# A change to a kernel

A Trainium2 kernel in raw Bass. Each change is traced through the code before it is run; then its result is given, and at the end why.

## The inputs

From the reference program:

~~~python
kernel_name = 'mk_gnn_resnorm_d1_gnn_r64_507f1e'
_drawn_inputs = setup_inputs
def setup_inputs(seed: int=0):
    np.random.seed(seed)
    _w = jnp.asarray
    def _rec_inputs():
        import jax
        import jax.numpy as jnp
        _gk = jax.random.key(seed)
        x = -0.0003713 + 1 * jax.random.normal(jax.random.fold_in(_gk, 1), (50000, 256), jnp.float32)
        src = jax.random.randint(jax.random.fold_in(_gk, 2), (12500,), 0, 50000, jnp.int32)
        dst = jnp.minimum((50000 * jax.random.uniform(jax.random.fold_in(_gk, 3), (12500,)) ** 2.0).astype(jnp.int32), 49999)
        _o = jnp.argsort(dst, stable=True)
        src = src[_o]
        dst = dst[_o]
        edge_type_8 = jax.random.randint(jax.random.fold_in(_gk, 12), (12500,), 0, 8, jnp.int32)
        return (x, src, dst, edge_type_8)
    x, src, dst, edge_type_8 = _rec_inputs()
    def _L0_gnn_setup():
        import jax, jax.numpy as jnp
        import numpy as np
        N_NODES = 50000
        N_EDGES = 12500
        IN_FEAT = 256
        OUT_FEAT = 256
        NUM_RELS = 8
        ALPHA = 0.5
        key = jax.random.key(seed)
        k1, k2, k3, k4, k5, k6 = jax.random.split(key, 6)
        x = jax.random.normal(k1, (N_NODES, IN_FEAT), dtype=jnp.float32)
        edge_index = jax.random.randint(k2, (2, N_EDGES), 0, N_NODES, dtype=jnp.int64)
        edge_type = jax.random.randint(k3, (N_EDGES,), 0, NUM_RELS, dtype=jnp.int64)
        gain = float(np.sqrt(2.0))
        lim_w = gain * float(np.sqrt(6.0 / (IN_FEAT + OUT_FEAT)))
        weight = jax.random.uniform(k4, (NUM_RELS, IN_FEAT, OUT_FEAT), dtype=jnp.float32, minval=-lim_w, maxval=lim_w)
        loop_weight = jax.random.uniform(k5, (IN_FEAT, OUT_FEAT), dtype=jnp.float32, minval=-lim_w, maxval=lim_w)
        h_bias = jnp.zeros((OUT_FEAT,), dtype=jnp.float32)
        return {'edge_index': edge_index, 'x': x, 'edge_type': edge_type, 'weight': weight, 'h_bias': h_bias, 'loop_weight': loop_weight}
    _L0_gnn_all = _L0_gnn_setup()
    _L0_gnn_in = {k: v for k, v in _L0_gnn_all.items() if k in ('weight', 'h_bias', 'loop_weight')}
    del _L0_gnn_all
    return {'x': x, 'src': src, 'dst': dst, 'edge_type_8': edge_type_8, 'L0_gnn_weight': _L0_gnn_in['weight'], 'L0_gnn_h_bias': _L0_gnn_in['h_bias'], 'L0_gnn_loop_weight': _L0_gnn_in['loop_weight']}
def setup_inputs(seed=0):
    import zlib
    import numpy as np
    out = dict(_drawn_inputs(seed))
    spreads = {'L0_gnn_h_bias': (0.0, 0.1)}
    factors = {}
    for name, (base, spread) in spreads.items():
        noise = np.random.default_rng([zlib.crc32(name.encode()), seed]).standard_normal(out[name].shape)
        drawn = base * np.exp(spread * noise) if base else spread * noise
        out[name] = jnp.asarray(drawn.astype(out[name].dtype))
    for name, factor in factors.items():
        out[name] = (out[name] * factor).astype(out[name].dtype)
    return out
~~~

## The kernel

This version passes the check below. Parts that the changes do not touch are left out, as marked.

~~~python
from contextlib import ExitStack
import numpy as np
import concourse.bass as bass
from concourse import mybir
ALU = mybir.AluOpType
ACT = mybir.ActivationFunctionType
F32 = mybir.dt.float32
F32R = mybir.dt.float32r
I32 = mybir.dt.int32
AX_X = mybir.AxisListType.X
P = 128
SKIP = 1 << 20
EPS = 1e-5
RUN = P - 1
XT_RING = 2
Y_RING = 4
BLOCK_RING = 4
LATE = 3
ROWS_RING = 4
FIX_RING = 8
FIRST = 8
DENSE = 4
class Phase:
    def __init__(self, kinds, n, before):
        self.kinds, self.n, self.size = kinds, n, len(kinds)
        self.before = dict(before)
    def after(self):
        return {k: v + self.n * self.kinds.count(k) for k, v in self.before.items()}
class Pair:
    def __init__(self, phases, at, s, j):
        self.phases, self.at, self.s, self.j = phases, at, s, j
        self.phase = phases[at]
        self.kind = self.phase.kinds[j]
        self.looped = not isinstance(s, int)
    def count(self, kinds):
        ph = self.phase
        fixed = sum(ph.before[k] + ph.kinds[:self.j].count(k) for k in kinds)
        per = sum(ph.kinds.count(k) for k in kinds)
        return self.s * per + fixed
    def fixed(self, kinds):
        ph = self.phase
        mine = sum(ph.before[k] + ph.kinds[:self.j].count(k) for k in kinds)
        return mine if self.looped else mine + self.s * sum(ph.kinds.count(k) for k in kinds)
    def turns(self, kinds, ring):
        ph = self.phase
        per = sum(ph.kinds.count(k) for k in kinds)
        if self.looped:
            assert per % ring == 0, (ph.kinds, kinds, ring)
            return self.s * (per // ring) + self.fixed(kinds) // ring
        return self.fixed(kinds) // ring
    def ahead(self, d):
        if self.looped:
            k = self.j + d
            step, j = k // self.phase.size, k % self.phase.size
            return Pair(self.phases, self.at, self.s + step if step else self.s, j)
        at, k = self.at, self.s * self.phase.size + self.j + d
        while k < 0:
            at -= 1
            if at < 0:
                return None
            k += self.phases[at].n * self.phases[at].size
        while k >= self.phases[at].n * self.phases[at].size:
            k -= self.phases[at].n * self.phases[at].size
            at += 1
            if at == len(self.phases):
                return None
        return Pair(self.phases, at, k // self.phases[at].size, k % self.phases[at].size)
def nth(p, kind, n):
    way = 1 if n > 0 else -1
    d = 0
    while n:
        d += way
        q = p.ahead(d)
        if q is None:
            return None
        if q.kind == kind:
            n -= way
    return q
def walk(eng, phases, step):
    for at, ph in enumerate(phases):
        peel = ph.n < 4
        def once(s):
            for j in range(ph.size):
                step(Pair(phases, at, s, j))
# ... lines 85 to 92 left out
def past(eng, sem):
    eng.sem_inc(sem, 1)
def wait(eng, sem, value):
    if isinstance(value, int) and value <= 0:
        return
    eng.wait_ge(sem, value)
def gnn_layernorm_kernel(nc, x, src, dst, rel, weight, bias, loop_weight, out):
    N, D = x.shape
    E = src.shape[0]
    R = weight.shape[0]
    KT = D // P
    C = float(np.float32(0.5) ** np.float32(0.5))
    EC = -(-E // P)
    EROWS, EREST = E // EC, E % EC
    MT = (E + R * (P - 1)) // P
    MPAIRS = -(-MT // 2)
    MTP = 2 * MPAIRS
    FT = -(-E // RUN)
    FPAIRS = -(-FT // 2)
    FTP = 2 * FPAIRS
    BROWS = 4 * P
    BLOCKS = N // BROWS
    LEFT = N - BLOCKS * BROWS
    assert 2 * P < LEFT < 3 * P and KT == 2 and FTP * RUN >= E
    REST = LEFT - 2 * P
    MAIN = 2 * BLOCKS + 2
    first, dense = FIRST, DENSE
    thin = MPAIRS // 8 - dense
    mix_rest = MPAIRS % 8
    fix_rest = FPAIRS % 8
    pause = MAIN - 8 * first - 8 * dense - 16 * thin - 2 * mix_rest - FPAIRS
    assert pause >= 4
    phases, before = [], {"m": 0, "g": 0, "f": 0}
    for kinds, n in (("m" * 8, first), ("gm" * 8, dense), ("gmm" * 8, thin), ("gmm" * mix_rest, 1), ("m" * pause, 1),
                     ("fm" * 8, FPAIRS // 8), ("m" * fix_rest + "f" * fix_rest, 1)):
        if kinds and n:
            phases.append(Phase(kinds, n, before))
            before = phases[-1].after()
    assert before == {"m": MAIN, "g": MPAIRS, "f": FPAIRS}
    FIX_FROM = MAIN - FPAIRS
    BEHIND = 4
    EARLY = FPAIRS - 3
    def written(fixed_main):
        return fixed_main // 2 - 3
    EARLY_ROW, EARLY_STEP = BROWS * written(FIX_FROM + BEHIND) - 3 * BROWS // 4, BROWS // 4
    assert all(EARLY_ROW + EARLY_STEP * i <= BROWS * written(FIX_FROM + i // 2 + BEHIND) for i in range(2 * EARLY))
    SORT_PER = 7
    assert EC % (2 * SORT_PER) == 0
    WINDOWS = 10
    CHUNKS = FTP // WINDOWS
    assert CHUNKS * WINDOWS == FTP and CHUNKS % 2 == 0 and WINDOWS <= 4 * BLOCK_RING
    UNIT = 8
    UNITS = -(-FTP // UNIT)
    KEYS = 1 + UNITS * UNIT * RUN + 1
    MROWS = FTP * RUN + 1
    grouped = nc.dram_tensor("grouped", (P * MTP, 2), I32).ap()
    message_rows = nc.dram_tensor("message_rows", (MROWS, D), F32).ap()
    padded_dst = nc.dram_tensor("padded_dst", (KEYS,), I32).ap()
    with ExitStack() as ctx:
        def sb(name, shape, dt):
            return ctx.enter_context(nc.sbuf_tensor(name, shape, dt))
        def sem(name):
            return ctx.enter_context(nc.semaphore(name))
# ... lines 156 to 158 left out
        w_main = sb("w_main", [P, KT * D], F32)
# ... lines 160 to 163 left out
        xt_high = sb("xt_high", [P, Y_RING, 2 * D], F32R)
        xt_low = sb("xt_low", [P, Y_RING, 2 * D], F32R)
        xt_full = sb("xt_full", [P, Y_RING, 2 * D], F32)
        gathered = sb("gathered", [P, 2 * ROWS_RING, D], F32)
        message_out = sb("message_out", [P, 4, D], F32)
        message_in = sb("message_in", [P, 8, D], F32)
        keys = sb("keys", [P, 2, UNIT * RUN], I32)
        same = sb("same", [P, 4, P], F32)
        ident = sb("ident", [P, P], F32)
        bias_b = sb("bias_b", [P, D], F32)
        list_at = sb("list_at", [P, MTP, 2], I32)
        src_at, edge_at = list_at[:, :, 0], list_at[:, :, 1]
        fix_at = sb("fix_at", [P, FTP], I32)
        src_stage = sb("src_stage", [P, 16], I32)
# ... lines 178 to 202 left out
        at = [0]
        def scratch(n, dt=F32):
            a = work[:, at[0]:at[0] + n]
            at[0] += n
            assert at[0] <= work.shape[1]
            return a if dt == F32 else a.bitcast(dt)
# ... lines 209 to 212 left out
        count, total, prior, tiles_f, incl, start, offset, tot_f = (scratch(R) for _ in range(8))
# ... lines 214 to 217 left out
        upper, ones = scratch(P), scratch(P)
# ... lines 219 to 225 left out
        xt_ps = [ctx.enter_context(nc.psum_tensor(f"xt_ps{i}", [P, 2 * D], F32)) for i in range(XT_RING)]
        y_ps = [ctx.enter_context(nc.psum_tensor(f"y_ps{i}", [P, 2 * D], F32)) for i in range(Y_RING)]
        misc_ps = ctx.enter_context(nc.psum_tensor("misc_ps", [P, 512], F32))
# ... lines 229 to 236 left out
        counts_ready = sem("counts_ready")
        counts_summed = sem("counts_summed")
# ... lines 239 to 252 left out
        low_done = sem("low_done")
# ... lines 254 to 300 left out
        def block_rows(table, b):
            return table[bass.ds(b * BROWS, BROWS), :].rearrange("(p t) d -> p t d", t=4)
        def ln_group(p):
            n = p.fixed("mf")
            return p.turns("mf", 2), (n // 2) % 4, n % 2
        def y_tile(p, t):
            if p.kind == "f":
                return y_fix[:, p.fixed("f") % FIX_RING, t, :]
            m = p.fixed("m")
            return y_out[:, (m // 2) % BLOCK_RING, 2 * (m % 2) + t, :]
        def has_carry(p, t):
            return t == 0 or nth(p, "f", 1) is not None
        def sort_step(p):
            return p.count("m") if p.at == 0 and not p.looped and p.s == 0 else None
        def product_tile(p, t):
            q = p.fixed("mgf")
            if p.kind == "f":
                return y_ps[(q + 2 * t) % Y_RING][:, 0:D]
            return y_ps[q % Y_RING][:, t * D:(t + 1) * D]
# ... lines 320 to 322 left out
        def needs_repair(eng):
            eng.wait_ge(flag_ready, 1)
            return eng.value_load(repair_flag[0:1, 0:1], min_val=0, max_val=1 << 20) > 0
# ... lines 326 to 333 left out
            def load_block(b, slot):
                if isinstance(b, int) and b == BLOCKS:
                    sp.dma_start(x_in[:, slot, 0:2, :], x[b * BROWS:b * BROWS + 2 * P, :].rearrange("(p t) d -> p t d", t=2)).then_inc(x_loaded[slot], 16)
                    sp.dma_start(x_in[0:REST, slot, 2, :], x[N - REST:N, :]).then_inc(x_rest_loaded, 16)
                elif not isinstance(b, int) or b < BLOCKS:
                    sp.dma_start(x_in[:, slot, :, :], block_rows(x, b)).then_inc(x_loaded[slot], 16)
# ... lines 340 to 363 left out
            def load_keys(u, slot):
                sp.dma_start(keys[:, slot, :], padded_dst[bass.ds(u * (UNIT * RUN) + 1, UNIT * RUN)].partition_broadcast(P)).then_inc(keys_loaded[slot], 16)
            for u in range(2):
                load_keys(u, u)
            def load_messages(i, slot):
                for t in range(2):
                    sp.dma_start(message_in[:, 2 * slot + t, :], message_rows[bass.ds((i + t) * RUN, P), :]).then_inc(message_loaded[slot], 16)
            def step(p):
                if p.kind == "f":
                    slot = p.fixed("f") % 4
                    following = p.count("f") + 4
                    if p.looped or following < FPAIRS:
                        sp.wait_ge(product, p.count("mgf") + 1)
                        load_messages(following * 2, slot)
                    if slot == 3:
                        unit = p.turns("f", 4)
                        uslot = (p.fixed("f") // 4) % 2
                        if p.looped or unit + 2 < UNITS:
                            sp.wait_ge(same_built, (unit + 1) * UNIT)
                            load_keys(unit + 2, uslot)
                after_p = p.ahead(5)
                if not p.looped and after_p is not None and after_p.kind == "f" and after_p.count("f") == 0:
                    for i in range(2):
                        sp.wait_ge(scattered[i], 32 * ((MPAIRS + 1 - i) // 2))
                    for f in range(min(4, FPAIRS)):
                        load_messages(2 * f, f)
                if p.kind != "m" or p.fixed("m") % 2 == 0:
                    return
                b, slot = p.turns("m", 2), (p.fixed("m") // 2) % BLOCK_RING
                if p.looped or b + 4 <= BLOCKS:
                    sp.wait_ge(turned, p.count("mgf") + 1)
                    load_block(b + 4, slot)
                if p.looped or b >= LATE:
                    store_block(b - LATE, (slot - LATE) % BLOCK_RING, nth(p, "m", -2 * LATE))
            def store_block(b, slot, ends):
                sp.wait_ge(normed, ends.count("mf") + 1)
                if isinstance(b, int) and b == BLOCKS:
                    sp.dma_start(out[b * BROWS:b * BROWS + 2 * P, :].rearrange("(p t) d -> p t d", t=2), y_out[:, slot, 0:2, :]).then_inc(stored[slot], 16)
                    sp.dma_start(out[N - REST:N, :], y_out[0:REST, slot, 2, :]).then_inc(rest_stored, 16)
                else:
                    sp.dma_start(block_rows(out, b), y_out[:, slot, :, :]).then_inc(stored[slot], 16)
# ... lines 405 to 425 left out
        def _(pool):
# ... lines 427 to 448 left out
            def gather(at_list, column, slot, t):
                nc.gpsimd.indirect_dma_start(gathered[:, 2 * slot + t, :], None, x,
                                             bass.IndirectOffsetOnAxis(ap=at_list[:, column:column + 1], axis=0),
                                             bounds_check=N - 1, oob_is_err=False).then_inc(rows_gathered[slot], 16)
# ... lines 453 to 482 left out
            def write_fixes(at_list, column, slot, t):
                nc.gpsimd.indirect_dma_start(out, bass.IndirectOffsetOnAxis(ap=at_list[:, column:column + 1], axis=0),
                                             y_fix[:, slot, t, :], None,
                                             bounds_check=N - 1, oob_is_err=False).then_inc(fix_scattered[slot], 16)
            def stage(p, kind, width, to, of, lead):
                base = p.count(kind) * 2 + lead
                if not p.looped:
                    skipped, width = max(0, -base), min(width, of.shape[1] - base)
                    if skipped >= width:
                        pool.sem_inc(staged, 1)
                        return
                    base, to = base + skipped, to[:, skipped:width]
                    width -= skipped
                nc.gpsimd.tensor_copy(to, of[:, bass.ds(base, width)]).then_inc(staged, 1)
            def wait_stored(blocks, turns=0):
                for i in range(BLOCK_RING):
                    pool.wait_ge(stored[i], 16 * (turns + (blocks + BLOCK_RING - 1 - i) // BLOCK_RING))
            def step(p):
                if p.kind == "m":
                    return
                if p.kind == "g":
                    slot, out_slot = p.fixed("g") % ROWS_RING, p.fixed("g") % 2
                    column = 2 * (p.fixed("g") % 8)
                    if column % 8 == 0:
                        stage(p, "g", 8, src_stage[:, column:column + 8], src_at, 2 * ROWS_RING)
                        stage(p, "g", 8, edge_stage[:, column:column + 8], edge_at, 0)
                        pool.wait_ge(staged, 2 * p.turns("g", 4) + 3)
                        past(pool, pool_past)
                    pool.wait_ge(turned, p.count("mgf") + 1)
                    if p.looped or p.count("g") + ROWS_RING < MPAIRS:
                        past(pool, pool_past)
                        for t in range(2):
                            gather(src_stage, column + t, slot, t)
                    else:
                        f = p.count("g") + ROWS_RING - MPAIRS
                        nc.gpsimd.memset(gathered[0:1, 2 * slot:2 * slot + 2, :], 0.0).then_inc(corner_zero, 1)
                        pool.wait_ge(corner_zero, f + 2)
                        pool.wait_ge(fix_lists_ready, 2)
                        for t in range(2):
                            gather(fix_at, 2 * f + t, slot, t)
                    pool.wait_ge(message_moved, p.count("g") + 1)
                    past(pool, pool_past)
                    for t in range(2):
                        nc.gpsimd.indirect_dma_start(message_rows, bass.IndirectOffsetOnAxis(ap=edge_stage[:, column + t:column + t + 1], axis=0),
                                                     message_out[:, 2 * out_slot + t, :], None,
                                                     bounds_check=MROWS - 1, oob_is_err=False).then_inc(scattered[out_slot], 16)
                    return
                slot = (MPAIRS + p.fixed("f")) % ROWS_RING
                column = 2 * (p.fixed("f") % 8)
                if column % 8 == 0:
                    if p.looped or p.count("f") > FIX_RING:
                        pool.wait_ge(moved, nth(p, "f", -1).count("mf") + 1)
                        past(pool, pool_past)
                    stage(p, "f", 8, fix_src_stage[:, column:column + 8], fix_at, 2 * ROWS_RING)
                    stage(p, "f", 8, fix_out_stage[:, column:column + 8], fix_at, -2 * BEHIND)
                    pool.wait_ge(staged, (MPAIRS + 3) // 4 * 2 + 2 * p.turns("f", 4) + 3)
                    past(pool, pool_past)
                if p.looped or p.count("f") + ROWS_RING < FPAIRS:
                    pool.wait_ge(turned, p.count("mgf") + 1)
                    past(pool, pool_past)
                    for t in range(2):
                        gather(fix_src_stage, column + t, slot, t)
                if p.looped or 0 <= p.count("f") - BEHIND < EARLY:
                    behind = nth(p, "f", -BEHIND)
                    pool.wait_ge(normed, behind.count("mf") + 1)
                    blocks = written(p.fixed("m"))
                    wait_stored(blocks, p.s * (p.phase.kinds.count("m") // 2 // BLOCK_RING) if p.looped else 0)
                    past(pool, pool_past)
                    for t in range(2):
                        write_fixes(fix_out_stage, column + t, behind.fixed("f") % FIX_RING, t)
            walk(pool, phases, step)
            end = Pair(phases, len(phases) - 1, 0, phases[-1].size - 1)
            for f in range(FPAIRS - BEHIND, FPAIRS):
                if f < EARLY:
                    wait_stored(written(MAIN))
                elif f == max(EARLY, FPAIRS - BEHIND):
                    wait_stored(BLOCKS + 1)
                    pool.wait_ge(rest_stored, 16)
                pool.wait_ge(normed, (end if f == FPAIRS - 1 else nth(end, "f", f + 1 - FPAIRS)).count("mf") + 1)
                for t in range(2):
                    write_fixes(fix_at, 2 * f + t, f % FIX_RING, t)
            for i in range(FIX_RING):
                pool.wait_ge(fix_scattered[i], 32 * ((FPAIRS + FIX_RING - 1 - i) // FIX_RING))
            with pool.If(needs_repair(pool)):
                pool.sem_inc(repair_open, 1)
                with pool.Fori(0, FTP) as i:
                    pool.wait_ge(rows_ready, i + 1)
                    past(pool, pool_past)
                    nc.gpsimd.indirect_dma_start(gathered[:, 0, :], None, x, bass.IndirectOffsetOnAxis(ap=rows_i[:, 0:1], axis=0),
                                                 bounds_check=N - 1, oob_is_err=False).then_inc(repair_gathered, 16)
                    pool.wait_ge(repair_result, i + 1)
                    past(pool, pool_past)
                    nc.gpsimd.indirect_dma_start(out, bass.IndirectOffsetOnAxis(ap=rows_i[:, 0:1], axis=0), repair_y, None,
                                                 bounds_check=N - 1, oob_is_err=False).then_inc(repair_written, 16)
                    pool.wait_ge(repair_written, 16 * i + 16)
                    pool.sem_inc(repair_done, 1)
        @block.vector
        def _(dve):
            steps = [0]
            def link(ins):
                steps[0] += 1
                ins.then_inc(dve_step, 1)
                dve.wait_ge(dve_step, steps[0])
# ... lines 586 to 601 left out
            link(nc.vector.tensor_tensor(oh, rel_f.unsqueeze(1).broadcast_to([P, R, EC]), riota.unsqueeze(2).broadcast_to([P, R, EC]), ALU.is_equal))
            nc.vector.tensor_reduce(count[:, :], oh, AX_X, ALU.add).then_inc(counts_ready, 1)
            link(nc.vector.tensor_tensor_scan(running[:, :], onehot[:, :], onehot[:, :], 0.0, ALU.add, ALU.max))
            link(nc.vector.tensor_copy(prior[:, 1:R], rn[:, 0:R - 1, EC - 1]))
            dve.wait_ge(loop_in, 16)
            link(nc.vector.tensor_scalar(w_main[:, :], loop_raw[:, :], C, None, ALU.mult))
            for k in range(KT):
                d = w_main[:, k * D + k * P:k * D + k * P + P]
                link(nc.vector.tensor_tensor(d, d, ident[:, :], ALU.add))
            link(nc.vector.tensor_copy(w_high[:, :], w_main[:, :]))
            nc.vector.tensor_tensor(w_low[:, :], w_main[:, :], w_high[:, :].bitcast(F32), ALU.subtract).then_inc(w_ready, 1)
            def prepare(k):
                if k == 1:
                    dve.wait_ge(counts_summed, 1)
                    link(nc.vector.tensor_copy(total[:, :], misc_ps[:, R:2 * R]))
                    link(nc.vector.tensor_scalar(tot_f[:, :], total[:, :], float(P - 1), None, ALU.add))
                    link(nc.vector.tensor_copy(tot_i[:, :], tot_f[:, :]))
                    link(nc.vector.tensor_scalar(tiles_i[:, :], tot_i[:, :], 7, None, ALU.logical_shift_right))
                    link(nc.vector.tensor_copy(tiles_f[:, :], tiles_i[:, :]))
                    link(nc.vector.tensor_tensor_scan(incl[:, :], tiles_f[:, :], tiles_f[:, :], 0.0, ALU.add, ALU.max))
                    link(nc.vector.tensor_tensor(start[:, :], incl[:, :], tiles_f[:, :], ALU.subtract))
                    link(nc.vector.scalar_tensor_tensor(out=offset[:, :], in0=start[:, :], scalar=float(P), in1=prior[:, :], op0=ALU.mult, op1=ALU.subtract))
                    link(nc.vector.scalar_tensor_tensor(out=count[:, :], in0=offset[:, :], scalar=-1.0, in1=misc_ps[:, 0:R], op0=ALU.add, op1=ALU.add))
                    link(nc.vector.tensor_tensor(pl, rn, count.unsqueeze(2).broadcast_to([P, R, EC]), ALU.add))
                    link(nc.vector.tensor_tensor(rn, pl, oh, ALU.mult))
                    link(nc.vector.tensor_reduce(pos_f[:, :], running.rearrange("p (r c) -> p c r", r=R), AX_X, ALU.add))
                if k == 2:
                    link(nc.vector.tensor_copy(pos_i[:, :], pos_f[:, :]))
                    link(nc.vector.tensor_scalar(hi_i[:, :], pos_i[:, :], 7, None, ALU.logical_shift_right))
                    link(nc.vector.tensor_scalar(lo_i[:, :], pos_i[:, :], P - 1, None, ALU.bitwise_and))
                    link(nc.vector.tensor_copy(hi_f[:, :], hi_i[:, :]))
                    link(nc.vector.tensor_copy(lo_f[:, :], lo_i[:, :]))
                    link(nc.vector.scalar_tensor_tensor(out=place_f[:, :], in0=lo_f[:, :], scalar=float(MTP), in1=hi_f[:, :], op0=ALU.mult, op1=ALU.add))
                    nc.vector.tensor_tensor(place_i[:, :], place_f[:, :], dead[:, :], ALU.add).then_inc(places_ready, 1)
                if k == 3:
                    ge = rel_ge[0:1, :].rearrange("p (k r) -> p k r", r=R - 1)
                    link(nc.vector.tensor_tensor(ge, iota_f[0:1, 0:MTP].unsqueeze(2).broadcast_to([1, MTP, R - 1]),
                                                 start[0:1, 1:R].unsqueeze(1).broadcast_to([1, MTP, R - 1]), ALU.is_ge))
                    link(nc.vector.tensor_reduce(rel_n[0:1, :], ge, AX_X, ALU.add))
                    link(nc.vector.tensor_scalar(w_offset[:, :], rel_n[0:1, :], float(KT * D), None, ALU.mult))
                if k == 4:
                    dve.wait_ge(keys_in, 32)
                    link(nc.vector.tensor_copy(key_f[0:FTP, :], key_i[0:FTP, :]))
                    link(nc.vector.tensor_copy(next_f[0:FTP, :], next_i[0:FTP, :]))
                    link(nc.vector.tensor_tensor(key_eq[0:FTP, :], key_f[0:FTP, :], next_f[0:FTP, :], ALU.is_equal))
                    link(nc.vector.scalar_tensor_tensor(out=key_at[0:FTP, :], in0=key_eq[0:FTP, :], scalar=float(SKIP), in1=key_f[0:FTP, :], op0=ALU.mult, op1=ALU.add))
                    nc.vector.memset(key_at[0:FTP, 0:1], float(SKIP)).then_inc(keys_ready, 1)
                if k == 5:
                    dve.wait_ge(keys_ready, 1)
                    dve.wait_ge(bound_made, 3)
                    link(nc.vector.tensor_tensor(key_eq[0:FTP, :], key_f[0:FTP, :], next_f[0:FTP, :], ALU.is_gt))
                    link(nc.vector.scalar_tensor_tensor(out=key_eq[0:FTP, :], in0=next_f[0:FTP, :], scalar=0.0, in1=key_eq[0:FTP, :],
                                                        op0=ALU.is_ge, op1=ALU.mult))
                    link(nc.vector.tensor_scalar(next_f[0:FTP, :], key_at[0:FTP, :], early_bound[0:FTP, 0:1], None, ALU.is_ge))
                    link(nc.vector.scalar_tensor_tensor(out=next_f[0:FTP, :], in0=key_at[0:FTP, :], scalar=float(N), in1=next_f[0:FTP, :],
                                                        op0=ALU.is_lt, op1=ALU.mult))
                    link(nc.vector.tensor_tensor(next_f[0:FTP, :], next_f[0:FTP, :], key_eq[0:FTP, :], ALU.add))
                    nc.vector.tensor_reduce(disorder[0:FTP, :], next_f[0:FTP, :], AX_X, ALU.add).then_inc(disorder_ready, 1)
                if k == 7:
                    dve.wait_ge(keys_turned, 1)
                    link(nc.vector.tensor_scalar(disorder[:, :], misc_ps[:, 384:385], 0.5, float(SKIP), ALU.is_gt, ALU.mult))
                    nc.vector.tensor_copy(repair_flag[:, :], disorder[0:1, :]).then_inc(flag_ready, 1)
                    nc.vector.tensor_copy(row_key[:, :], misc_ps[:, 128:128 + FTP]).then_inc(fix_lists_ready, 1)
                    nc.vector.tensor_scalar(fix_at[:, :], misc_ps[:, 256:256 + FTP], disorder[:, 0:1], None, ALU.add).then_inc(fix_lists_ready, 1)
                    dve.wait_ge(fix_lists_ready, 2)
            def low(p):
                if p is None or p.kind != "m":
                    return
                slot = p.fixed("mgf") % Y_RING
                dve.wait_ge(copied, p.count("mgf") + 1)
                nc.vector.tensor_tensor(xt_low[:, slot, :], xt_ps[slot % XT_RING][:, :], xt_high[:, slot, :].bitcast(F32), ALU.subtract).then_inc(low_done, 1)
            def same_keys(p):
                if p is None or p.kind != "f":
                    return
                slot, unit_slot = p.fixed("f") % 4, (p.fixed("f") // 4) % 2
                if slot == 0:
                    dve.wait_ge(keys_loaded[unit_slot], 16 * (p.turns("f", 8) + 1))
                user = nth(p, "f", -2)
                if user is not None:
                    dve.wait_ge(product, user.count("mgf") + 1)
                for t in range(2):
                    key = row_key[:, bass.ds(p.count("f") * 2 + t, 1)]
                    k0 = (2 * slot + t) * RUN
                    to = same[:, 2 * (slot % 2) + t, :]
                    nc.vector.tensor_scalar(to[:, 1:P], keys[:, unit_slot, k0:k0 + RUN], key, None, ALU.is_equal).then_inc(same_built, 0 + 1)
                    nc.vector.tensor_scalar(to[:, 0:1], keys[:, unit_slot, k0 + RUN - 1:k0 + RUN], key, None, ALU.is_equal).then_inc(same_built, 1)
            def reciprocals(p):
                if p is None or p.kind == "g":
                    return
                g, slot, half = ln_group(p)
                if half == 0:
                    return
                dve.wait_ge(std_ready, g + 1)
                wait(dve, normed, (g - 3) * 2)
                nc.vector.reciprocal(rstd[:, slot, :], std[:, slot, :]).then_inc(rstd_ready, 1)
            def shifts(p):
                if p is None or p.kind == "g":
                    return
                g, slot, half = ln_group(p)
                if half == 0:
                    return
                dve.wait_ge(rstd_ready, g + 1)
                nc.vector.scalar_tensor_tensor(out=shift[:, slot, :], in0=mean_var[:, slot, :, 0], scalar=-1.0, in1=rstd[:, slot, :],
                                               op0=ALU.mult, op1=ALU.mult).then_inc(scale_ready, 1)
            def aggregate(p):
                if p is None or p.kind == "g":
                    return
                g, slot, half = ln_group(p)
                dve.wait_ge(stats_done, p.count("mf") * 2 + 2)
                past(dve, dve_past)
                for t in range(2):
                    nc.vector.bn_aggr(mean_var[:, slot, 2 * half + t, :], stats[:, slot, 2 * half + t, :]).then_inc(moments, 1)
# ... lines 714 to 716 left out
            def step(p):
                low(p.ahead(2))
                prepare(sort_step(p))
                same_keys(p.ahead(3))
                if sort_step(p) == 0:
                    dve.wait_ge(weights_in, 32)
                if p.kind != "g":
                    g, slot, half = ln_group(p)
                    q = p.fixed("mgf") % Y_RING
                    dve.wait_ge(product, p.count("mgf") + 1)
                    if p.kind == "m" and p.fixed("m") % 2 == 0:
                        m = p.fixed("m") // 2
                        wait(dve, stored[m % BLOCK_RING], 16 * p.turns("m", 2 * BLOCK_RING))
                    if p.kind == "f":
                        wait(dve, fix_scattered[p.fixed("f") % FIX_RING], 32 * p.turns("f", FIX_RING))
                    bias_2 = bias_b[:, :].unsqueeze(1).broadcast_to([P, 2, D])
                    if p.kind == "m":
                        m = p.fixed("m")
                        to = y_out[:, (m // 2) % BLOCK_RING, 2 * (m % 2):2 * (m % 2) + 2, :]
                        nc.vector.tensor_tensor(to, y_ps[q][:, :].rearrange("p (t d) -> p t d", t=2), bias_2, ALU.add).then_inc(moved, 1)
                    else:
                        for t in range(2):
                            if has_carry(p, t):
                                dve.wait_ge(carried, p.count("f") * 2 + t + 1)
                            last = nc.vector.tensor_tensor(y_tile(p, t), product_tile(p, t), bias_b[:, :], ALU.add)
                        last.then_inc(moved, 1)
                reciprocals(p.ahead(-2))
                aggregate(p.ahead(-1))
                shifts(p.ahead(-2))
                if p.kind != "g":
                    n = p.count("mf")
                    dve.wait_ge(moved, n + 1)
                    past(dve, dve_past)
                    for t in range(2):
                        nc.vector.bn_stats(stats[:, slot, 2 * half + t, :], y_tile(p, t)).then_inc(stats_done, 1)
# ... lines 752 to 756 left out
            with dve.If(needs_repair(dve)):
# ... lines 758 to 764 left out
                with dve.Fori(0, FTP) as i:
                    def then(ins, k):
                        ins.then_inc(repair_chain, 1)
                        dve.wait_ge(repair_chain, i * 9 + k)
                        past(dve, dve_past)
# ... lines 770 to 781 left out
                    with dve.Fori(0, CHUNKS // 2) as c:
                        for half in range(2):
                            dve.wait_ge(chunk_used, i * CHUNKS + c * 2 + half + 1)
                            past(dve, dve_past)
                            for k in range(WINDOWS):
                                last = nc.vector.tensor_scalar(masks[half][:, k, :], own_keys[:, :], edge_key[:, bass.ds((c * 2 + half) * WINDOWS + k, 1)], None, ALU.is_equal)
                            last.then_inc(masks_built, 1)
                    dve.wait_ge(masks_built, i * CHUNKS + CHUNKS)
                    dve.sem_inc(own_keys_used, 1)
# ... lines 791 to 803 left out
        def _(act):
            def copy_xt(p):
                if p is None:
                    return
                n, slot = p.count("mgf"), p.fixed("mgf") % Y_RING
                act.wait_ge(turned, n + 1)
                wait(act, product, n - Y_RING + 1)
                to = xt_high if p.kind == "m" else xt_full
                nc.scalar.activation(to[:, slot, :], xt_ps[slot % XT_RING][:, :], ACT.Copy).then_inc(copied, 1)
            def carry(p, t):
                if p is None or p.kind != "f":
                    return
                if not has_carry(p, t):
                    return
                nxt = p if t == 0 else nth(p, "f", 1)
                slot = nxt.fixed("f") % 4
                act.wait_ge(message_loaded[slot], 32 * (nxt.turns("f", 4) + 1))
                if t == 0:
                    act.wait_ge(tile_sum, p.count("f") + 1)
                else:
                    act.wait_ge(product, p.count("mgf") + 1)
                nc.scalar.activation(message_in[0:1, 2 * slot + 1 - t, :], product_tile(p, t)[0:1, :], ACT.Copy).then_inc(carried, 1)
            def move_message(p):
                if p is None or p.kind != "g":
                    return
                q, slot = p.fixed("mgf") % Y_RING, p.fixed("g") % 2
                act.wait_ge(product, p.count("mgf") + 1)
                wait(act, scattered[slot], 32 * p.turns("g", 2))
                nc.scalar.activation(message_out[:, 2 * slot:2 * slot + 2, :], y_ps[q][:, :].rearrange("p (t d) -> p t d", t=2),
                                     ACT.Copy, scale=C).then_inc(message_moved, 1)
            def deviation(p):
                if p is None or p.kind == "g":
                    return
                g, slot, half = ln_group(p)
                if half == 0:
                    return
                act.wait_ge(moments, (g + 1) * 4)
                nc.scalar.activation(std[:, slot, :], mean_var[:, slot, :, 1], ACT.Sqrt, bias=eps[:, 0:1]).then_inc(std_ready, 1)
            def norm(p, t):
                if p.kind == "g":
                    return
                g, slot, half = ln_group(p)
                if t == 0:
                    act.wait_ge(scale_ready, g + 1)
                i = 2 * half + t
                a = nc.scalar.activation(y_tile(p, t), y_tile(p, t), ACT.Identity, scale=rstd[:, slot, i:i + 1], bias=shift[:, slot, i:i + 1])
                if t == 1:
                    a.then_inc(normed, 1)
# ... lines 852 to 857 left out
            def step(p):
                copy_xt(p.ahead(6))
                deviation(p.ahead(2))
                carry(p.ahead(4), 0)
                norm(p, 0)
                carry(p.ahead(4), 1)
                move_message(p.ahead(4))
                norm(p, 1)
            walk(act, phases, step)
            with act.If(needs_repair(act)):
                act.wait_ge(repair_open, 1)
                with act.Fori(0, FTP) as i:
                    act.wait_ge(repair_turned, i + 1)
                    past(act, act_past)
                    nc.scalar.activation(xt_full[:, 0, 0:D], xt_ps[0][:, 0:D], ACT.Copy).then_inc(repair_copied, 1)
                    act.wait_ge(repair_var, i + 1)
                    past(act, act_past)
# ... lines 875 to 879 left out
        def _(pe):
            def turn(p):
                if p is None:
                    return
                n, q = p.count("mgf"), p.fixed("mgf")
                if p.kind == "m":
                    m = p.fixed("m")
                    slot = (m // 2) % BLOCK_RING
                    if m % 2 == 0:
                        pe.wait_ge(x_loaded[slot], 16 * (p.turns("m", 2 * BLOCK_RING) + 1))
                    elif not p.looped and p.count("m") == MAIN - 1:
                        pe.wait_ge(x_rest_loaded, 16)
                    rows = [x_in[:, slot, 2 * (m % 2) + t, :] for t in range(2)]
                else:
                    gf = p.fixed("gf")
                    pe.wait_ge(rows_gathered[gf % ROWS_RING], 32 * (p.turns("gf", ROWS_RING) + 1))
                    rows = [gathered[:, 2 * (gf % ROWS_RING) + t, :] for t in range(2)]
                before = p.ahead(-1)
                if before is not None:
                    wait(pe, copied, n - 1)
                    wait(pe, low_done, before.count("m"))
                for t in range(2):
                    for k in range(KT):
                        last = nc.tensor.transpose(xt_ps[q % XT_RING][:, t * D + k * P:t * D + (k + 1) * P], rows[t][:, k * P:(k + 1) * P], ident[:, :])
                last.then_inc(turned, 1)
            def multiply(p, offsets):
                n, q = p.count("mgf"), p.fixed("mgf") % Y_RING
                pe.wait_ge(copied, n + 1)
                if p.kind == "m":
                    pe.wait_ge(low_done, p.count("m") + 1)
                for d in (Y_RING, 2):
                    user = p.ahead(-d)
                    if user is None or (d == 2 and "f" not in (p.kind, user.kind)):
                        continue
                    if user.kind == "g":
                        pe.wait_ge(message_moved, user.count("g") + 1)
                    else:
                        pe.wait_ge(moved, user.count("mf") + 1)
                for t in range(2):
                    to = product_tile(p, t)
                    def part(xt, w, k, start, stop):
                        return nc.tensor.matmul(to, xt[:, q, t * D + k * P:t * D + (k + 1) * P], w, start=start, stop=stop)
                    for k in range(KT):
                        ws = slice(k * D, (k + 1) * D)
                        end = k == KT - 1
                        if p.kind == "m":
                            part(xt_high, w_low[:, ws], k, k == 0, False)
                            part(xt_low, w_high[:, ws], k, False, False)
                            last = part(xt_high, w_high[:, ws], k, False, end)
                        elif p.kind == "g":
                            last = part(xt_full, w_rel[:, bass.ds(offsets[t] + k * D, D)], k, k == 0, end)
                        else:
                            part(xt_full, w_main[:, ws], k, k == 0, False)
                    if p.kind == "f":
                        f = p.count("f")
                        slot = p.fixed("f") % 4
                        if t == 0:
                            pe.wait_ge(message_loaded[slot], 32 * (p.turns("f", 4) + 1))
                            pe.wait_ge(same_built, f * 4 + 4)
                        wait(pe, carried, f * 2 + t)
                        last = nc.tensor.matmul(to, same[:, 2 * (slot % 2) + t, :], message_in[:, 2 * slot + t, :], start=False, stop=True)
                        if t == 0:
                            last.then_inc(tile_sum, 1)
                last.then_inc(product, 1)
            pe.wait_ge(pool_consts, 12)
            first_pair = Pair(phases, 0, 0, 0)
            turn(first_pair)
            turn(first_pair.ahead(1))
            pe.wait_ge(w_ready, 1)
            def step(p):
                offsets = None
                if p.kind == "g":
                    n = p.count("g") * 2
                    offsets = [pe.value_load(w_offset[0:1, bass.ds(n + t, 1)], min_val=0, max_val=(R - 1) * KT * D) for t in range(2)]
                turn(p.ahead(2))
                multiply(p, offsets)
                if sort_step(p) == 0:
                    pe.wait_ge(counts_ready, 1)
                    nc.tensor.matmul(misc_ps[:, 0:R], upper[:, :], count[:, :], start=True, stop=True)
                    nc.tensor.matmul(misc_ps[:, R:2 * R], ones[:, :], count[:, :], start=True, stop=True).then_inc(counts_summed, 1)
                if sort_step(p) == 6:
                    pe.wait_ge(keys_ready, 1)
                    nc.tensor.transpose(misc_ps[:, 128:128 + FTP], key_f[0:FTP, :], ident[0:FTP, 0:FTP])
                    nc.tensor.transpose(misc_ps[:, 256:256 + FTP], key_at[0:FTP, :], ident[0:FTP, 0:FTP])
                    pe.wait_ge(disorder_ready, 1)
                    nc.tensor.matmul(misc_ps[:, 384:385], ones[0:FTP, :], disorder[0:FTP, :], start=True, stop=True).then_inc(keys_turned, 1)
            walk(pe, phases, step)
            with pe.If(needs_repair(pe)):
                pe.wait_ge(repair_open, 1)
                pe.sem_inc(chunk_used, 2)
                with pe.Fori(0, FTP) as i:
                    pe.wait_ge(repair_gathered, 16 * i + 16)
                    past(pe, pe_past)
                    for k in range(KT):
                        last = nc.tensor.transpose(xt_ps[0][:, k * P:(k + 1) * P], gathered[:, 0, k * P:(k + 1) * P], ident[:, :])
                    last.then_inc(repair_turned, 1)
                    pe.wait_ge(repair_copied, i + 1)
                    past(pe, pe_past)
# ... lines 978 to 980 left out
                    with pe.Fori(0, CHUNKS // 2) as c:
                        for half in range(2):
# ... lines 983 to 985 left out
                            for k in range(WINDOWS):
                                last = nc.tensor.matmul(to, masks[half][:, k, :], message_chunk[half][:, k, :], start=False, stop=False)
                            last.then_inc(chunk_used, 1)
                    nc.tensor.matmul(to, zero[:, 0:P], zero[:, 0:D], start=False, stop=True).then_inc(repair_product, 1)
_INS = ["x", "src", "dst", "edge_type_8", "L0_gnn_weight", "L0_gnn_h_bias", "L0_gnn_loop_weight"]
def kernel(**inputs):
# ... lines 992 to 995 left out
    for name in _INS:
        a = np.ascontiguousarray(inputs[name])
        arrays[f"in_{name}"] = a
        args.append(nc.dram_tensor(f"in_{name}", a.shape, mybir.dt.from_np(a.dtype), kind="ExternalInput").ap())
    args.append(nc.dram_tensor("out_rows", inputs["x"].shape, F32, kind="ExternalOutput").ap())
# ... lines 1001 to 1004 left out
~~~

## The check

Each version is built for the chip and then run in the instruction-level simulator with its race detector on. The run must end, and the outputs must be finite and agree with the reference within bounds. A version can fail by a data race, a semaphore race, a deadlock, NaN or inf, wrong values, a read of memory that it has not written, or a refusal by the build. The simulator fills memory that was never written with NaN and refuses most reads of bytes that still belong to an earlier tile.

## Change 1, to the kernel above

~~~diff
--- before.py
+++ after.py
@@ -19,6 +19,8 @@
 ROWS_RING = 4
 FIX_RING = 8
 FIRST = 8
+PLAIN = (0, 3, 6)
+TAIL = 4
 DENSE = 4
 class Phase:
     def __init__(self, kinds, n, before):
@@ -32,11 +34,17 @@
         self.phase = phases[at]
         self.kind = self.phase.kinds[j]
         self.looped = not isinstance(s, int)
+        self.plain = self.kind != "m" or (at == 0 and j in PLAIN)
     def count(self, kinds):
         ph = self.phase
         fixed = sum(ph.before[k] + ph.kinds[:self.j].count(k) for k in kinds)
         per = sum(ph.kinds.count(k) for k in kinds)
         return self.s * per + fixed
+    def splits(self):
+        if self.at == 0:
+            split = [j not in PLAIN for j in range(self.phase.size)]
+            return self.s * sum(split) + sum(split[:self.j])
+        return self.count("m") - self.phases[0].n * len(PLAIN)
     def fixed(self, kinds):
         ph = self.phase
         mine = sum(ph.before[k] + ph.kinds[:self.j].count(k) for k in kinds)
@@ -119,12 +127,13 @@
     first, dense = FIRST, DENSE
     thin = MPAIRS // 8 - dense
     mix_rest = MPAIRS % 8
-    fix_rest = FPAIRS % 8
+    mixed = (FPAIRS - TAIL) // 8
+    fix_rest = FPAIRS - 8 * mixed - TAIL
     pause = MAIN - 8 * first - 8 * dense - 16 * thin - 2 * mix_rest - FPAIRS
     assert pause >= 4
     phases, before = [], {"m": 0, "g": 0, "f": 0}
     for kinds, n in (("m" * 8, first), ("gm" * 8, dense), ("gmm" * 8, thin), ("gmm" * mix_rest, 1), ("m" * pause, 1),
-                     ("fm" * 8, FPAIRS // 8), ("m" * fix_rest + "f" * fix_rest, 1)):
+                     ("fm" * 8, mixed), ("fm" * fix_rest + "m" * TAIL + "f" * TAIL, 1)):
         if kinds and n:
             phases.append(Phase(kinds, n, before))
             before = phases[-1].after()
@@ -168,7 +177,7 @@
         message_out = sb("message_out", [P, 4, D], F32)
         message_in = sb("message_in", [P, 8, D], F32)
         keys = sb("keys", [P, 2, UNIT * RUN], I32)
-        same = sb("same", [P, 4, P], F32)
+        same = sb("same", [P, 8, P], F32)
         ident = sb("ident", [P, P], F32)
         bias_b = sb("bias_b", [P, D], F32)
         list_at = sb("list_at", [P, MTP, 2], I32)
@@ -611,7 +620,7 @@
             link(nc.vector.tensor_copy(w_high[:, :], w_main[:, :]))
             nc.vector.tensor_tensor(w_low[:, :], w_main[:, :], w_high[:, :].bitcast(F32), ALU.subtract).then_inc(w_ready, 1)
             def prepare(k):
-                if k == 1:
+                if k == 0:
                     dve.wait_ge(counts_summed, 1)
                     link(nc.vector.tensor_copy(total[:, :], misc_ps[:, R:2 * R]))
                     link(nc.vector.tensor_scalar(tot_f[:, :], total[:, :], float(P - 1), None, ALU.add))
@@ -625,7 +634,7 @@
                     link(nc.vector.tensor_tensor(pl, rn, count.unsqueeze(2).broadcast_to([P, R, EC]), ALU.add))
                     link(nc.vector.tensor_tensor(rn, pl, oh, ALU.mult))
                     link(nc.vector.tensor_reduce(pos_f[:, :], running.rearrange("p (r c) -> p c r", r=R), AX_X, ALU.add))
-                if k == 2:
+                if k == 1:
                     link(nc.vector.tensor_copy(pos_i[:, :], pos_f[:, :]))
                     link(nc.vector.tensor_scalar(hi_i[:, :], pos_i[:, :], 7, None, ALU.logical_shift_right))
                     link(nc.vector.tensor_scalar(lo_i[:, :], pos_i[:, :], P - 1, None, ALU.bitwise_and))
@@ -665,7 +674,7 @@
                     nc.vector.tensor_scalar(fix_at[:, :], misc_ps[:, 256:256 + FTP], disorder[:, 0:1], None, ALU.add).then_inc(fix_lists_ready, 1)
                     dve.wait_ge(fix_lists_ready, 2)
             def low(p):
-                if p is None or p.kind != "m":
+                if p is None or p.plain:
                     return
                 slot = p.fixed("mgf") % Y_RING
                 dve.wait_ge(copied, p.count("mgf") + 1)
@@ -676,13 +685,13 @@
                 slot, unit_slot = p.fixed("f") % 4, (p.fixed("f") // 4) % 2
                 if slot == 0:
                     dve.wait_ge(keys_loaded[unit_slot], 16 * (p.turns("f", 8) + 1))
-                user = nth(p, "f", -2)
+                user = nth(p, "f", -4)
                 if user is not None:
                     dve.wait_ge(product, user.count("mgf") + 1)
                 for t in range(2):
                     key = row_key[:, bass.ds(p.count("f") * 2 + t, 1)]
                     k0 = (2 * slot + t) * RUN
-                    to = same[:, 2 * (slot % 2) + t, :]
+                    to = same[:, 2 * slot + t, :]
                     nc.vector.tensor_scalar(to[:, 1:P], keys[:, unit_slot, k0:k0 + RUN], key, None, ALU.is_equal).then_inc(same_built, 0 + 1)
                     nc.vector.tensor_scalar(to[:, 0:1], keys[:, unit_slot, k0 + RUN - 1:k0 + RUN], key, None, ALU.is_equal).then_inc(same_built, 1)
             def reciprocals(p):
@@ -808,7 +817,7 @@
                 n, slot = p.count("mgf"), p.fixed("mgf") % Y_RING
                 act.wait_ge(turned, n + 1)
                 wait(act, product, n - Y_RING + 1)
-                to = xt_high if p.kind == "m" else xt_full
+                to = xt_full if p.plain else xt_high
                 nc.scalar.activation(to[:, slot, :], xt_ps[slot % XT_RING][:, :], ACT.Copy).then_inc(copied, 1)
             def carry(p, t):
                 if p is None or p.kind != "f":
@@ -897,7 +906,7 @@
                 before = p.ahead(-1)
                 if before is not None:
                     wait(pe, copied, n - 1)
-                    wait(pe, low_done, before.count("m"))
+                    wait(pe, low_done, before.splits())
                 for t in range(2):
                     for k in range(KT):
                         last = nc.tensor.transpose(xt_ps[q % XT_RING][:, t * D + k * P:t * D + (k + 1) * P], rows[t][:, k * P:(k + 1) * P], ident[:, :])
@@ -905,8 +914,8 @@
             def multiply(p, offsets):
                 n, q = p.count("mgf"), p.fixed("mgf") % Y_RING
                 pe.wait_ge(copied, n + 1)
-                if p.kind == "m":
-                    pe.wait_ge(low_done, p.count("m") + 1)
+                if not p.plain:
+                    pe.wait_ge(low_done, p.splits() + 1)
                 for d in (Y_RING, 2):
                     user = p.ahead(-d)
                     if user is None or (d == 2 and "f" not in (p.kind, user.kind)):
@@ -922,10 +931,12 @@
                     for k in range(KT):
                         ws = slice(k * D, (k + 1) * D)
                         end = k == KT - 1
-                        if p.kind == "m":
+                        if not p.plain:
                             part(xt_high, w_low[:, ws], k, k == 0, False)
                             part(xt_low, w_high[:, ws], k, False, False)
                             last = part(xt_high, w_high[:, ws], k, False, end)
+                        elif p.kind == "m":
+                            last = part(xt_full, w_main[:, ws], k, k == 0, end)
                         elif p.kind == "g":
                             last = part(xt_full, w_rel[:, bass.ds(offsets[t] + k * D, D)], k, k == 0, end)
                         else:
@@ -937,7 +948,7 @@
                             pe.wait_ge(message_loaded[slot], 32 * (p.turns("f", 4) + 1))
                             pe.wait_ge(same_built, f * 4 + 4)
                         wait(pe, carried, f * 2 + t)
-                        last = nc.tensor.matmul(to, same[:, 2 * (slot % 2) + t, :], message_in[:, 2 * slot + t, :], start=False, stop=True)
+                        last = nc.tensor.matmul(to, same[:, 2 * slot + t, :], message_in[:, 2 * slot + t, :], start=False, stop=True)
                         if t == 0:
                             last.then_inc(tile_sum, 1)
                 last.then_inc(product, 1)
@@ -945,6 +956,9 @@
             first_pair = Pair(phases, 0, 0, 0)
             turn(first_pair)
             turn(first_pair.ahead(1))
+            pe.wait_ge(counts_ready, 1)
+            nc.tensor.matmul(misc_ps[:, 0:R], upper[:, :], count[:, :], start=True, stop=True)
+            nc.tensor.matmul(misc_ps[:, R:2 * R], ones[:, :], count[:, :], start=True, stop=True).then_inc(counts_summed, 1)
             pe.wait_ge(w_ready, 1)
             def step(p):
                 offsets = None
@@ -953,10 +967,6 @@
                     offsets = [pe.value_load(w_offset[0:1, bass.ds(n + t, 1)], min_val=0, max_val=(R - 1) * KT * D) for t in range(2)]
                 turn(p.ahead(2))
                 multiply(p, offsets)
-                if sort_step(p) == 0:
-                    pe.wait_ge(counts_ready, 1)
-                    nc.tensor.matmul(misc_ps[:, 0:R], upper[:, :], count[:, :], start=True, stop=True)
-                    nc.tensor.matmul(misc_ps[:, R:2 * R], ones[:, :], count[:, :], start=True, stop=True).then_inc(counts_summed, 1)
                 if sort_step(p) == 6:
                     pe.wait_ge(keys_ready, 1)
                     nc.tensor.transpose(misc_ps[:, 128:128 + FTP], key_f[0:FTP, :], ident[0:FTP, 0:FTP])
~~~

### Trace

1. The diff, in order.
- `PLAIN = (0, 3, 6)`, `TAIL = 4`: new constants.
- `Pair.plain`, `Pair.splits()`: which pairs skip the high/low split, and how many split pairs precede a pair.
- `mixed`, `fix_rest`, last phases: the order of the final f and m pairs.
- `same`: 4 to 8 tiles; its indices in `same_keys` and `multiply`; the reuse wait becomes `nth(p, "f", -4)`.
- `prepare`: old blocks 1 and 2 run at steps 0 and 1.
- `low`, `copy_xt`, `turn`, `multiply`: plain m pairs use `xt_full` and `w_main`; `low_done` is counted by `splits()`.
- The two count matmuls into `misc_ps` move before the walk.

2. Constants. EC=98, MT=13516//128=105, MPAIRS=53, FT=99, FPAIRS=50, FTP=100, BLOCKS=97, MAIN=196. thin=2, mix_rest=5, mixed=46//8=5, fix_rest=50-40-4=6, pause=196-64-32-32-10-50=8. m total: 64+32+32+10+8+40+(6+4)=196. f total: 40+6+4=50. The `before` assertion holds. Looped phases keep their kinds strings, so the divisibility asserts in `turns` see the same strings; only the fm count drops from 6 to 5. `walk` is partly left out, but 5 is not below 4.

3. Does `splits()` match the increments of `low_done`? `low` increments once per non-plain pair. In phase 0 five of eight split: pair 0 plain, 1 and 2 split. For pair 1, splits()=0 and `multiply` waits for 1; for pair 2 it waits for 2; pair 3 is plain; pair 4 waits for 3. Looped, j=0: `before` is (s-1, j=7), giving 5(s-1)+4. At the first g, `before` is (7,7): 35+4=39, the split pairs among 0..62, exactly those that must be finished. From phase 1 on, count("m")-8*3: 64-24=40 at the boundary. The counts are exact.

4. Is a transpose bank overwritten too soon? `turn(p)` writes `xt_ps[q % 2]`, last used by pair n-2. `wait(pe, copied, n - 1)` covers copies 0..n-2, and `before.splits()` covers the lows up to n-2. A plain pair's bank is read only by ScalarE, whose `copied` is awaited. Closed.

5. Are the `xt_full` slots safe in phase 0? `copy_xt` waits `product` for n-3, so pair n-4's multiply, of either kind, has finished with the slot. Plain pair 0 writes `xt_full[:,0]`; `multiply` waits `copied` n+1 and reads `xt_full` at the same q. `xt_low` is rewritten only after `copied` n+1, itself behind product n-4. Any alias of `xt_full` would sit in left-out lines; none is printed.

6. The plain product: `part(xt_full, w_main[:, ws], k, k == 0, end)`, fp32 by fp32, the operands f pairs already multiply. Two k parts: start at 0, stop at 1. Tile t=1 starts in the same 2 KiB bank after t=0 has closed. The Trainium skill's PSUM page says `first_mm` clears bits and not data, so t=0's columns survive. `w_main` is written before `w_ready`, which the PE awaits before the walk. Numerically this equals the unsplit product.

7. The count matmuls. New PE order: `pool_consts`, turn 0, turn 1, `counts_ready`, two matmuls, `w_ready`. Can this lock? VectorE increments `counts_ready` after the reduce into `count`; the printed lines from there to `w_ready` wait only on `loop_in` and its own chain. `upper` and `ones` are constants in scratch; the wait for `pool_consts` 12 precedes, as it did for the old position. Lows for pairs 0 and 1 before the walk, if any (lines left out), need turns 0 and 1, issued first. At VectorE step 0, `low(pair 2)` needs turn 2, at PE step 0, which needs copied 1 and low_done 0. No cycle. `prepare(0)` then waits `counts_summed`.

8. Does running `prepare` a step earlier expose an unwritten operand? Block 0 reads `misc_ps` after `counts_summed`, `prior` and `running` after linked operations, and `oh` linked. Its write to `count` follows the PE's read through `counts_summed`. Block 1 reads `pos_f` (linked in step 0) and `dead`, whose writer is left out; if it is among the GpSimd constants, the order holds through `pool_consts`, PE and `counts_summed`. Blocks 3 to 7 stay put, so `start` precedes block 3. PE's later writes to `misc_ps` at step 6 come behind `keys_ready` from block 4, after VectorE's reads. Good.

9. The `same` ring: tile `2*slot + t`, slot f%4, tiles 0..7. f=4 reuses f=0's tiles and waits `product` of f=0. Looped, four f back lies one iteration behind; `ahead` yields s-1. PE uses the same index and waits `same_built` f*4+4, four increments per f. `keys` is not released early: before reload at slot 3 SP also waits that f's `product`, which implies the whole unit was built; f=47 loads nothing (13<13 false). Growth is 2 KiB per partition; the total cannot be formed.

10. The tail: indices 0..11 are fm pairs (f 40..45, m 186..191), 12..15 m 192..195, 16..19 f 46..49. Does the fix writer wait on stores never made? At f=46, `written(196)`=95 blocks. SP stores block 94 at m=195 (b=97), index 15, before f=46; it needs norm of m=189, index 7. At f=45, written(191)=92, and block 91 is stored at m=189. Both met. The EARLY assertion demands 95 for i//2=46, and later f's have at least the m count it assumes.

11. Four f in a row. f at q uses `y_ps[q]` and `y_ps[q+2]`; f at q+2 reuses both and waits `moved` of q through d=2. VectorE's move waits `carried`, so ScalarE has finished reading. ScalarE at index 15 does `carry` of index 19, needing product 19, hence moved 17; VectorE step 17 needs carry of f=47, done at ScalarE index 13. `same_keys` of f=49 runs in VectorE step 16 and waits only product of f=45. Messages for f=48 and 49 are loaded at f=44 and 45. `mf` before the tail is 226, even, so groups pair up.

12. Pool in the tail: gathers for f=49 go out at f=45. `stage` at f=48: base 104, width -4, `sem_inc` path; the out list from 88 is right for behind=44. Its wait, moved of f=47, needs fix scatter 39, issued at f=43. `end` is the last f, so `nth(end, "f", -3)` is f=46. No cycle.

13. No fault stands. The riskiest new access is the plain pairs' use of `xt_full` in phase 0; `wait(act, product, n - Y_RING + 1)` and `pe.wait_ge(copied, n + 1)` close it. What remains is unseen: SBUF room and scratch placement. The forecast is a pass.

Verdict before the run: it passes the check (chance of passing: 86 in 100).

### Result

The version passed the check.

## Why change 1 passed

A near version failed with a semaphore race:

~~~text
SemaphoreRace: PE (I-8519) waits for semaphore $131 low_done >= 1, which can be met by DVE (I-2942) (incremented it to 1) and also by DVE (I-2945) (incremented it to 3): on hardware the wait may pass after either.
~~~

From that version to this one (the hunks that bear on the fault; 4 others are left out):

~~~diff
--- before.py
+++ after.py
@@ -20,5 +20,5 @@
 FIX_RING = 8
 FIRST = 8
-PLAIN = (2, 5, 7)
+PLAIN = (0, 3, 6)
 TAIL = 4
 DENSE = 4
@@ -41,4 +41,9 @@
         per = sum(ph.kinds.count(k) for k in kinds)
         return self.s * per + fixed
+    def splits(self):
+        if self.at == 0:
+            split = [j not in PLAIN for j in range(self.phase.size)]
+            return self.s * sum(split) + sum(split[:self.j])
+        return self.count("m") - self.phases[0].n * len(PLAIN)
     def fixed(self, kinds):
         ph = self.phase
@@ -670,8 +675,5 @@
                     dve.wait_ge(fix_lists_ready, 2)
             def low(p):
-                if p is None or p.kind != "m":
-                    return
-                if p.plain:
-                    dve.sem_inc(low_done, 1)
+                if p is None or p.plain:
                     return
                 slot = p.fixed("mgf") % Y_RING
@@ -905,5 +907,5 @@
                 if before is not None:
                     wait(pe, copied, n - 1)
-                    wait(pe, low_done, before.count("m"))
+                    wait(pe, low_done, before.splits())
                 for t in range(2):
                     for k in range(KT):
@@ -914,5 +916,5 @@
                 pe.wait_ge(copied, n + 1)
                 if not p.plain:
-                    pe.wait_ge(low_done, p.count("m") + 1)
+                    pe.wait_ge(low_done, p.splits() + 1)
                 for d in (Y_RING, 2):
                     user = p.ahead(-d)
~~~

The weak place is the count behind `low_done`: plain pairs have no low part, yet PE's waits need an exact count. The near version filled the gap with `dve.sem_inc(low_done, 1)` beside `tensor_tensor(...).then_inc(low_done, 1)`.

With its `PLAIN = (2, 5, 7)`, pairs 0 and 1 split and pair 2 is plain. Likely DVE I-2942 is pair 0's subtraction and I-2945, the third increment, is pair 2's bare one. Nothing printed holds that one until the subtractions complete. PE's wait for 1 (`before.count("m")` in pair 2's `turn`, or `p.count("m") + 1` in pair 0's `multiply`; the message does not say which) could then pass without pair 0's subtraction.

The deciding rule is the message's: a wait must not be open to either increment. The Trainium skill's PSUM page agrees that a sequencer-only increment may fire while engine work is in flight.

Here `if p is None or p.plain: return` leaves only completion increments from VectorE, whose queue that page calls strict FIFO. `before.splits()` and `p.splits() + 1` count exactly those: waits of 1, 2 and 3 for pairs 1, 2 and 4, and 39 at the first g. What the near version would do on a chip: not run.

The trace in hindsight. Step 3 decided it: one increment per non-plain pair, matched by `splits()`. It recounted values but did not ask which kind of instruction increments, the near version's fault.

Step 9 is false in "four f back lies one iteration behind": a looped trip holds eight f, so the last four look back within the same trip; only the first four reach `s-1`. The wait still names the right f.

Step 11 is false in "needing product 19": for f=49, t=0 waits `tile_sum`, and t=1 returns because `nth(p, "f", 1)` is None. Moved 17 is still needed, through `multiply`.

Steps 5, 7, 8 and 9 left aliases, early lows, the writer of `dead` and the space total to left-out lines; the pass settles these for the check.

To carry over. When a change makes some trips skip an engine operation that increments a semaphore, check that the waits count the increments that remain, and that any bare `sem_inc` on the same semaphore that a wait did not count is ordered after that wait or after the increments that it counted.
